# A change to a kernel

A Trainium2 kernel in raw Bass. Each change is traced through the code before it is run; then its result is given, and at the end why.

## The inputs

From the reference program:

~~~python
kernel_name = 'mk_macaron_d1_jaxref_r4_401141'
_drawn_inputs = setup_inputs
def setup_inputs(seed: int=0):
    np.random.seed(seed)
    _w = jnp.asarray
    def _L0_attn_setup():
        import jax, jax.numpy as jnp
        import numpy as np
        B, L, D, H = (2, 512, 256, 16)
        d = D // H
        key = jax.random.key(seed)
        ks = jax.random.split(key, 6)
        X = jax.random.normal(ks[0], (B, L, D), dtype=jnp.float32)
        scale = 0.02
        Wq = scale * jax.random.normal(ks[1], (D, D), dtype=jnp.float32)
        Wk = scale * jax.random.normal(ks[2], (D, D), dtype=jnp.float32)
        Wv = scale * jax.random.normal(ks[3], (D, D), dtype=jnp.float32)
        Wc = scale * jax.random.normal(ks[4], (D, D), dtype=jnp.float32)
        Ltri = scale * jax.random.normal(ks[5], (H, d, d), dtype=jnp.float32)
        return {'X': X, 'Wq': Wq, 'Wk': Wk, 'Wv': Wv, 'Wc': Wc, 'Ltri': Ltri}
    _L0_attn_in = _L0_attn_setup()
    def _L0_ffn_setup():
        import math
        import jax, jax.numpy as jnp
        import numpy as np
        TOP_K = 2
        CAP_FACTOR = 1.25
        CLAMP = 10000.0
        key = jax.random.key(seed)
        k1, k2, k3, k4, k5 = jax.random.split(key, 5)
        B, S, D, F, E = (4, 512, 256, 1024, 8)
        std = 0.02
        return {'x': jax.random.normal(k1, (B, S, D), dtype=jnp.float32), 'Wr': jax.random.normal(k2, (D, E), dtype=jnp.float32) * std, 'W1': jax.random.normal(k3, (E, D, F), dtype=jnp.float32) * std, 'W3': jax.random.normal(k4, (E, D, F), dtype=jnp.float32) * std, 'W2': jax.random.normal(k5, (E, F, D), dtype=jnp.float32) * std}
    _L0_ffn_in = _L0_ffn_setup()
    _d = {'L0_attn_X': _L0_attn_in['X'], 'L0_attn_Wq': _L0_attn_in['Wq'], 'L0_attn_Wk': _L0_attn_in['Wk'], 'L0_attn_Wv': _L0_attn_in['Wv'], 'L0_attn_Wc': _L0_attn_in['Wc'], 'L0_attn_Ltri': _L0_attn_in['Ltri'], 'L0_ffn_Wr': _L0_ffn_in['Wr'], 'L0_ffn_W1': _L0_ffn_in['W1'], 'L0_ffn_W3': _L0_ffn_in['W3'], 'L0_ffn_W2': _L0_ffn_in['W2']}
    _x0 = _d['L0_attn_X']
    _d['L0_attn_X'] = jax.random.normal(jax.random.fold_in(jax.random.key(seed), 1), (4, 2048, 256), dtype=_x0.dtype)
    del _x0
    return _d
def setup_inputs(seed=0):
    import zlib
    import numpy as np
    out = dict(_drawn_inputs(seed))
    spreads = {}
    factors = {'L0_attn_Wq': 3.036,
     'L0_attn_Wk': 2.973,
     'L0_attn_Wv': 3.026,
     'L0_attn_Wc': 2.998,
     'L0_attn_Ltri': 4.086,
     'L0_ffn_Wr': 12.063,
     'L0_ffn_W1': 3.937,
     'L0_ffn_W3': 3.898,
     'L0_ffn_W2': 3.884}
    for name, (base, spread) in spreads.items():
        noise = np.random.default_rng([zlib.crc32(name.encode()), seed]).standard_normal(out[name].shape)
        drawn = base * np.exp(spread * noise) if base else spread * noise
        out[name] = jnp.asarray(drawn.astype(out[name].dtype))
    for name, factor in factors.items():
        out[name] = (out[name] * factor).astype(out[name].dtype)
    return out
~~~

## The kernel

This version passes the check below. Parts that the changes do not touch are left out, as marked.

~~~python
from contextlib import ExitStack
import concourse.bass as bass
from concourse import mybir
F32 = mybir.dt.float32
F32R = mybir.dt.float32r
BF16 = mybir.dt.bfloat16
F16 = mybir.dt.float16
I32 = mybir.dt.int32
U32 = mybir.dt.uint32
ALU = mybir.AluOpType
ACT = mybir.ActivationFunctionType
AX_X = mybir.AxisListType.X
# ... lines 13 to 18 left out
F = 1024
KF = F // P
# ... lines 21 to 24 left out
BIG, SMALL = 4, 3
UPE = CAP // P
MIN_UNITS, GAP = 13, 15
MAX_BIG, MAX_SMALL, MAX_TILES = 3, 4, 6
RESULTS = {SMALL: (0, 2, 1), BIG: (0, 2, 3, 1)}
TAIL = 2 * BIG
SLOTS = E * CAP
WCOLS = KD * 2 * F + KF * D
W2AT = KD * 2 * F
PIECES = 12
PIECE = WCOLS // PIECES
QUAD = 4
# ... lines 37 to 48 left out
EPS = 1e-5
# ... lines 50 to 58 left out
MG = 8
NCH = T // P
CB = 2048 // P
MGS = NCH // MG
MQ = MG // QUAD
# ... lines 64 to 72 left out
def mm3(pe, out, a, b, first, last):
    pe.matmul(out, a[0], b[0], start=first, stop=False)
    pe.matmul(out, a[0], b[1], start=False, stop=False)
    return pe.matmul(out, a[1], b[0], start=False, stop=last)
# ... lines 77 to 85 left out
def inverse_root(dve, y, seed, v):
    dve.tensor_scalar(seed, v.bitcast(I32), 1, None, ALU.logical_shift_right)
    dve.drain()
    dve.tensor_scalar(y.bitcast(I32), seed, -1.0, RSQRT_SEED, ALU.mult, ALU.add)
    dve.drain()
    for _ in range(3):
        s = seed.bitcast(F32)
        dve.tensor_tensor(s, y, y, ALU.mult)
        dve.drain()
        dve.scalar_tensor_tensor(s, s, -0.5, v, ALU.mult, ALU.mult)
        dve.drain()
        dve.scalar_tensor_tensor(y, s, 1.5, y, ALU.add, ALU.mult)
        dve.drain()
class Norm:
    def __init__(self, m, name, n):
        self.n = n
        self.stats = m.sb(name + "_stats", [P, n, 6])
        self.mv = m.sb(name + "_mv", [P, n, 2])
        self.var = m.sb(name + "_var", [P, n])
        self.rstd = m.sb(name + "_rstd", [P, n])
        self.seed = m.sb(name + "_seed", [P, n], I32)
# ... lines 107 to 120 stand in the diff
                                 ALU.mult, ALU.mult).then_inc(done, 1)
class Router:
    def __init__(self, m, k, n, rank_bank, table_bank, rank_at=0):
        self.k, self.table_bank, self.rank_bank, self.RANK_AT = k, table_bank, rank_bank, rank_at
        self.ring = n // QUAD
        self.lg = m.sb("r_lg", [P, n, E])
        self.rest = m.sb("r_rest", [P, n, E])
        self.same = m.sb("r_same", [P, n, E])
        self.key = m.sb("r_key", [P, n, E])
        self.top = m.sb("r_top", [P, n, TOPK])
        self.left = m.sb("r_left", [P, n, TOPK])
# ... lines 132 to 174 left out
    def choose_made(self, dve, raw):
        n = raw.shape[1]
        dve.tensor_scalar(self.lg[:, 0:n], raw, -CLAMP, CLAMP, ALU.max, ALU.min)
        self.choose_top(dve, n)
    def choose_scaled(self, dve, raw, rstd):
        n = raw.shape[1]
        dve.tensor_tensor(self.lg[:, 0:n], raw, rstd.unsqueeze(2).broadcast_to([P, n, E]), ALU.mult)
# ... lines 182 to 200 left out
    def choose_top(self, dve, n):
        dve.drain()
        self.first_of(dve, self.lg[:, 0:n], 0)
        dve.scalar_tensor_tensor(self.rest[:, 0:n], self.oh[:, 0:n, 0, :], -TAKEN, self.lg[:, 0:n], ALU.mult, ALU.add)
        dve.drain()
        self.first_of(dve, self.rest[:, 0:n], 1)
        dve.tensor_tensor(self.chosen[:, 0:n], self.oh[:, 0:n, 0, :], self.oh[:, 0:n, 1, :],
                          ALU.add).then_inc(self.chosen_ready, 1)
    def weigh(self, act, g, n):
        act.wait_ge(self.diff_ready, g + 1)
        act.activation(self.exp[:, 0:n], self.diff[:, 0:n], ACT.Exp).then_inc(self.exp_ready, 1)
# ... lines 212 to 223 left out
    def place_first(self, dve, g, n):
        oh, ohpos = self.oh[:, 0:n], self.ohpos[:, 0:n]
        dve.wait_ge(self.rank_made, g + 1)
        dve.tensor_tensor(self.pos[:, 0:n], self.rank_out(n),
                          self.k.region[:].unsqueeze(1).broadcast_to([P, n, E]), ALU.add).then_inc(self.rank_read, 1)
        dve.tensor_reduce(self.more[:], self.chosen[:, 0:n].rearrange("p c e -> p e c"), AX_X, ALU.add)
        dve.drain()
        dve.tensor_tensor(self.seen[:], self.seen[:], self.more[:], ALU.add).then_inc(self.seen_ready, 1)
        dve.tensor_tensor(ohpos, oh, self.pos[:, 0:n].unsqueeze(2).broadcast_to([P, n, TOPK, E]), ALU.mult)
        dve.wait_ge(self.exp_ready, g + 1)
        dve.tensor_scalar(self.den[:, 0:n], self.exp[:, 0:n], 1.0, 1e-12, ALU.add, ALU.add)
        dve.drain()
        dve.tensor_reduce(self.slotf[:, 0:n], ohpos, AX_X, ALU.add)
        dve.reciprocal(self.prob[:, 0:n, 0], self.den[:, 0:n])
        dve.drain()
    def place_rest(self, dve, b, q, rows):
# ... lines 240 to 242 left out
        dve.scalar_tensor_tensor(self.rank[:, 0:n], self.left[:, 0:n], float(CAP), self.slotf[:, 0:n], ALU.mult, ALU.add)
# ... lines 244 to 252 left out
        dve.tensor_tensor(self.colf[b][:, 0:n], col, self.drop[:, 0:n], ALU.add).then_inc(self.placed, 1)
# ... lines 254 to 256 left out
        dve.tensor_tensor(rows, self.gates[:, 0:n, 0, :], self.gates[:, 0:n, 1, :], ALU.add).then_inc(self.gated, 1)
# ... lines 258 to 267 left out
    def pick_cols(self, dve, g, b, q, i):
        dve.wait_ge(self.placed, g + 1)
        wait(dve, self.tabled, q + 1 - self.ring)
        for c in range(QUAD):
            code = self.k.code[:, q * QUAD + c:q * QUAD + c + 1]
            for j in range(TOPK):
                ins = dve.tensor_scalar(self.picked_col[:, self.ring_at(q) + c, j, :], self.k.steps[:],
                                        self.colf[b][:, i * QUAD + c, j:j + 1], code, ALU.is_equal, ALU.mult)
        ins.then_inc(self.cols_ready, 1)
    def tabulate(self, pe, q, first, last):
# ... lines 278 to 282 left out
        for c in range(QUAD):
            for j in range(TOPK):
                ins = pe.matmul(self.table_bank[:, 0:SCOLS], self.picked_row[:, self.ring_at(q) + c, j, :],
                                self.picked_col[:, self.ring_at(q) + c, j, :],
                                start=(first and c == 0 and j == 0), stop=(last and c == QUAD - 1 and j == TOPK - 1))
        ins.then_inc(self.tabled, 1)
    def read_table(self, dve, marks, token):
# ... lines 290 to 296 left out
        dve.scalar_tensor_tensor(token[:, 0:SCOLS], self.codes[:], -float(CODE), self.unfilled[:], ALU.add,
                                 ALU.add).then_inc(self.slots_ready, 1)
# ... lines 299 to 302 left out
    def read_counts(self, dve):
        dve.wait_ge(self.count_made, 1)
        dve.tensor_scalar(self.lg[:, 0, :], self.rank_bank[:, self.RANK_AT:self.RANK_AT + E], float(CAP), float(P - 1),
                          ALU.min, ALU.add).then_inc(self.count_read, 1)
    def tiles(self, dve, table):
# ... lines 308 to 320 left out
        dve.tensor_tensor(units, units, odd, ALU.add)
        dve.drain()
        dve.tensor_scalar(oddi, units, 3.0, -2.0, ALU.mult, ALU.add)
# ... lines 324 to 328 left out
        dve.scalar_tensor_tensor(units, odd, -3.0, units, ALU.mult, ALU.add)
        dve.tensor_scalar(table.small[:], odd, 1.0, None, ALU.add)
        dve.drain()
        dve.tensor_scalar(units, units, -6.0, 0.25, ALU.add, ALU.mult)
        dve.drain()
        dve.tensor_copy(table.big[:], units)
        dve.scalar_tensor_tensor(count, odd, 2.0, units, ALU.add, ALU.add)
        dve.drain()
        dve.tensor_tensor_scan(scan, count, zero, 0.0, ALU.add, ALU.add)
# ... lines 338 to 340 left out
class Ahead:
    def __init__(self, m):
        self.xrow = m.sb("xrow", [P, BIG, DX])
        self.rows_loaded = [m.sem(f"rows_loaded{i}") for i in range(2)]
        self.x_first = [m.sem(f"x1_first{i}") for i in range(MG // 2)]
        self.x_loaded = [m.sem(f"x1_loaded{b}") for b in range(3)]
    def gather(self, pool, xn, token, phase):
        for sub in range(BIG):
            pool.indirect_dma_start(
                self.xrow[:, sub, :], None, xn, bass.IndirectOffsetOnAxis(ap=token[:, sub:sub + 1], axis=0),
                bounds_check=ROWS - 1, oob_is_err=True).then_inc(self.rows_loaded[phase], 16)
    def load_x1(self, sp, x1, x1_g):
        for i in range(MG // 2):
            sp.dma_start(x1[:, 0, 2 * i:2 * i + 2], x1_g[0][:, 2 * i:2 * i + 2]).then_inc(self.x_first[i], 16)
# ... lines 355 to 359 left out
class Setup:
# ... lines 361 to 422 left out
    def numbers(self, dve):
        k = self.k
        dve.wait_ge(self.masks0, 1)
        dve.tensor_scalar(k.experts_left[:], k.expert_i[:], -1.0, float(E), ALU.mult, ALU.add)
        dve.tensor_copy(k.region[:], k.region_i[:])
        dve.tensor_copy(k.steps[:], k.steps_i[:])
        dve.tensor_scalar(k.token[:], k.token[:], float(CODE), None, ALU.add)
        dve.tensor_scalar(k.spare_code[:], k.spare[:, 0:BIG], float(CODE), None, ALU.add)
# ... lines 431 to 492 left out
def load_expert(sp, w, e, raw, raw_loaded):
    w1, w3, w2 = w
    pick = (lambda t: t[e]) if isinstance(e, int) else (lambda t: t[bass.ds(e, 1)].rearrange("o a b -> (o a) b"))
    for q in range(PIECES):
        if q * PIECE < W2AT:
            kk, col = divmod(q * PIECE, 2 * F)
            src = pick(w1 if col < F else w3)[kk * P:(kk + 1) * P, col % F:col % F + PIECE]
            dst = piece(raw, q)
        else:
            row = (q * PIECE - W2AT) // D * P
            src = pick(w2)[row:row + PIECE // D * P, :].rearrange("(k p) d -> p k d", p=P)
            dst = piece(raw, q).rearrange("p (k d) -> p k d", d=D)
        sp.dma_start(dst, src).then_inc(raw_loaded[q], 16)
def wait_raw(eng, raw_loaded, n, q=None):
    if q is None:
        for q in range(PIECES):
            eng.wait_ge(raw_loaded[q], 16 * (n + 1))
    else:
        eng.wait_ge(raw_loaded[q], 16 * (n + 1))
def route_phase(nc, k, attention, x_in, xn_out, x1_out, out, slot_token, w, slot_a, raw, raw_loaded, ahead,
                tiles_out):
    with ExitStack() as ctx:
# ... lines 515 to 520 left out
        turn_banks = [m.ps(f"turn{i}") for i in range(2)]
# ... lines 522 to 536 left out
        w_low = m.sem("w_low")
# ... lines 538 to 541 left out
        x_g, x1_g, xn_g = (t[0:T, :].rearrange("(g c p) d -> g p c d", p=P, c=NB) for t in (x_in, x1_out, xn_out))
        def slot(b):
            return (b + 1) % RING
        def loads(b):
            return b // RING + (b % RING != 0)
        def chunks(g):
            return GROUPS[g][1] * NB
        def pair(g, p):
            return GROUPS[g][0] * NB // 2 + p
        def quad(g, i):
            return GROUPS[g][0] * NB // QUAD + i
        def quads(g):
# ... lines 554 to 560 stand in the diff
                    sp.dma_start(xin[:, slot(b)], x_g[b]).then_inc(x_loaded[slot(b)], 16)
                def next_load(b):
                    sp.wait_ge(xn_ready, NB // 2 * (b + 1))
                    load(b + RING)
                def store(b):
                    sp.dma_start(xn_g[b], xn[:, slot(b)]).then_inc(xn_stored[slot(b)], 16)
                for i in range(NB // 2):
                    sp.dma_start(xin[:, slot(0), 2 * i:2 * i + 2], x_g[0][:, 2 * i:2 * i + 2]).then_inc(x_first[i], 16)
                sp.wait_ge(wr_blank, 1)
                su.load_router(sp)
                load(1)
                load(2)
                su.load(sp)
                load(3)
                for g, (b, n) in enumerate(GROUPS):
                    for i in range(n):
                        if b + i + RING < BLOCKS:
                            next_load(b + i)
                    if g == 1:
                        load_expert(sp, w, 0, raw, raw_loaded)
# ... lines 581 to 588 stand in the diff
            def _(act):
                def norm_pair(g, p):
                    if p == 0:
                        act.wait_ge(n_ready, g + 1)
                    b = GROUPS[g][0] + 2 * p // NB
                    if 2 * p % NB == 0:
                        wait(act, xn_stored[slot(b)], 16 * (b // RING))
                    for c in (2 * p, 2 * p + 1):
                        ins = act.activation(at(xn, g, c)[:, 0:D], at(xin, g, c), ACT.Identity,
                                             scale=norm[g % 2].rstd[:, c:c + 1], bias=norm[g % 2].shift[:, c:c + 1])
                    ins.then_inc(xn_ready, 1)
# ... lines 600 to 616 left out
                def high_w(q):
                    wait_raw(act, raw_loaded, 0, q)
                    act.activation(piece(slot_a[:, 0], q), piece(raw, q), ACT.Copy).then_inc(w_high, 1)
# ... lines 620 to 636 left out
                for g in range(GR):
                    if g + 1 < GR:
                        front(g + 1, lambda: r.weigh(act, g, chunks(g)))
                    else:
                        r.weigh(act, g, chunks(g))
# ... lines 642 to 650 left out
            @block.vector
            def _(dve):
# ... lines 653 to 668 left out
                def low_w(q):
                    dve.wait_ge(w_high, q + 1)
                    dve.tensor_tensor(piece(slot_a[:, 1], q), piece(raw, q), piece(slot_a[:, 0], q).bitcast(F32),
                                      ALU.subtract).then_inc(w_low, 1)
# ... lines 673 to 684 left out
                for g in range(GR):
# ... lines 686 to 692 left out
                    for i in quads(g):
                        r.pick_cols(dve, g, g % 2, quad(g, i), i)
# ... lines 695 to 701 left out
                for q in range(LOW_BY_POOL, PIECES):
                    low_w(q)
                r.tiles(dve, tiles_out)
            @block.gpsimd
            def _(pool):
                su.make_masks(pool)
                pool.wait_ge(su.marks, 1)
                for g in range(GR - 1):
                    for i in quads(g):
                        r.pick_rows(pool, g, g % 2, quad(g, i), i)
                    if g >= 1:
                        for q in range(2 * g - 2, 2 * g):
                            pool.wait_ge(w_high, q + 1)
                            pool.tensor_tensor(piece(slot_a[:, 1], q), piece(raw, q), piece(slot_a[:, 0], q).bitcast(F32),
                                               ALU.subtract).then_inc(w_low, 1)
                pool.wait_ge(cleared, 16 * 3)
                for i in range(RING):
                    pool.wait_ge(xn_stored[i], 16 * (BLOCKS // RING))
                pool.wait_ge(r.slots_ready, 1)
                ahead.gather(pool, xn_out, slot_token, 0)
            @block.tensor
            def _(pe):
                def turn(g, p):
                    n = pair(g, p)
                    pe.wait_ge(xn_ready, n + 1)
                    wait(pe, xnT_ready, n - 1)
                    bank = turn_banks[n % 2]
                    for c in range(2):
                        for h in range(KD):
                            to = (h * 2 + c) * P
                            ins = pe.transpose(bank[:, to:to + P], at(xn, g, 2 * p + c)[:, h * P:(h + 1) * P], k.ident[:])
                    ins.then_inc(turned, 1)
                def logits(g, i):
                    q = quad(g, i)
# ... lines 736 to 752 left out
                def front(g):
                    pairs = chunks(g) // 2
                    for p in range(pairs):
                        turn(g, p)
# ... lines 757 to 793 left out
def expert_phase(nc, k, name, phase, xn, acc, slot_token, w, slot_a, raw, raw_loaded, ahead, table, loaded):
    with ExitStack() as ctx:
# ... lines 796 to 810 left out
        h = [m.sb("h_hi", [P, KF, WIDE], F32R), m.sb("h_lo", [P, KF, WIDE], F32R)]
# ... lines 812 to 828 left out
        y_made = m.sem("y_made")
# ... lines 830 to 834 left out
        w_low = m.sem("w_low")
        WORDS = 16 * BIG
        def counts(eng, e):
            return (eng.value_load(table.first[0:1, bass.ds(e, 1)], min_val=0, max_val=E * MAX_TILES),
                    eng.value_load(table.big[0:1, bass.ds(e, 1)], min_val=1, max_val=MAX_BIG),
                    eng.value_load(table.small[0:1, bass.ds(e, 1)], min_val=1, max_val=MAX_SMALL))
        def expert(eng, tile, e, s):
            f, big, small = counts(eng, e)
            tile(e, s, SMALL, True, e * UPE, f)
            with eng.Fori(0, big) as t:
                tile(e, s, BIG, False, e * UPE + SMALL + t * BIG, eng.snap(f + 1 + t))
            behind = eng.snap(f + 1 + big)
            at = eng.snap(e * UPE + SMALL + big * BIG)
            with eng.Fori(0, small) as t:
# ... lines 849 to 859 stand in the diff
                sp.wait_ge(w_low, PIECES * E)
                load_expert(sp, w, 0, raw, raw_loaded)
                wait_raw(sp, raw_loaded, loaded + E - 2)
                if phase == 0:
                    sp.wait_ge(w_low, PIECES * (E + 1))
                    sp.wait_ge(all_added, 1)
                    ahead.load_x1(sp, rows_of(raw), groups_of(acc))
            @block.gpsimd
            def _(pool):
                def gather(at, g):
                    wait_alone(pool, x_turned, KD * g + 2 * KD, k.passed)
# ... lines 871 to 874 left out
                def add(subs):
                    for sub in subs:
                        pool.indirect_dma_start(
                            acc, bass.IndirectOffsetOnAxis(ap=y_token[:, sub:sub + 1], axis=0),
                            yrow[:, sub, :], None, bounds_check=ROWS - 1, oob_is_err=True,
                            compute_op=ALU.add).then_inc(y_added, 16)
                def meta(g, adds):
                    if adds:
                        pool.wait_ge(y_added, WORDS * g - WORDS)
# ... lines 884 to 889 left out
                def hold(e, subs, at, g):
                    wait_alone(pool, held, g + 2, k.passed)
                    wait_alone(pool, x_loaded, WORDS * g + WORDS, k.passed)
# ... lines 893 to 896 left out
                def tile(e, subs, at, behind, g, adds=True):
                    hold(e, subs, at, g)
                    if adds:
                        wait_alone(pool, y_kept, BIG * g + BIG, k.passed)
                        add(range(BIG))
                    meta(g + 1, adds)
                    gather(behind, g)
                def expert(e, adds=True):
                    f, big, small = counts(pool, e)
                    at = e * UPE
                    tile(e, SMALL, at, at + SMALL if isinstance(e, int) else pool.snap(at + SMALL), f, adds)
                    with pool.Fori(0, big) as t:
                        own = pool.snap(at + SMALL + t * BIG)
                        tile(e, BIG, own, pool.snap(own + BIG), pool.snap(f + 1 + t))
                    number = pool.snap(f + 1 + big)
                    at_small = pool.snap(at + SMALL + big * BIG)
                    rest = pool.snap(at + UPE - at_small - small * SMALL)
                    with pool.Fori(0, small) as t:
                        own = pool.snap(at_small + t * SMALL)
                        last = pool.snap((t - small + MAX_SMALL + 1) // MAX_SMALL)
                        behind = nc.s_assert_within(
                            own + SMALL + last * rest, 0, SCOLS,
                            skip_runtime_bounds_check_because="counts are clamped: a column behind a tile, or the region's end")
                        tile(e, SMALL, own, pool.snap(behind), pool.snap(number + t))
# ... lines 921 to 933 left out
                add(range(BIG))
                pool.wait_ge(y_added, WORDS * n)
# ... lines 936 to 939 left out
                for sub, kept in zip(RESULTS[SMALL], (1, BIG - 1, BIG)):
                    wait_alone(pool, y_kept, BIG * n + BIG + kept, k.passed)
                    add((sub,))
                wait_alone(pool, y_added, WORDS * n + 16 * SMALL, k.passed)
                pool.nop().then_inc(all_added, 1)
                wait_alone(pool, x_loaded, WORDS * n + WORDS, k.passed)
            @block.tensor
            def _(pe):
                pe.nop().then_inc(x_turned, KD)
                pe.nop().then_inc(y_made, 1)
                def turn(n_loaded, subs=BIG):
                    pe.wait_ge(x_loaded, n_loaded)
                    for half in range(KD):
                        for sub in range(subs):
                            ins = pe.transpose(psx[:, half, sub * P:(sub + 1) * P],
                                               xrow[:, sub, half * P:(half + 1) * P], k.ident[:])
                        ins.then_inc(x_turned, 1)
                def tile(e, s, subs, first, at, g):
# ... lines 958 to 961 left out
                    def second(f, sub):
                        at = W2AT + f * D
                        own, bank = slice(sub * P, (sub + 1) * P), ybank[sub]
                        pe.matmul(bank[:].rearrange("p (u d) -> p u d", u=2), h[0][:, f, own],
                                  both[:, :, at:at + D], start=(f == 0), stop=False)
                        return pe.matmul(bank[:, D:2 * D], h[1][:, f, own], both[:, 0, at:at + D],
                                         start=False, stop=(f == KF - 1))
                    if first:
                        pe.wait_ge(w_low, PIECES * (e + 1))
                    pe.wait_ge(x_ready, g + 1)
                    for f in range(KF):
                        pe.wait_ge(hid_ready, KF * g + f + 1)
                        if f == 1:
                            pe.wait_ge(y_kept, BIG * g + 2 * BIG - 1)
                        for ps, base in ((ps1[f % 2], 0), (ps3[f % 2], F)):
                            for kk in range(KD):
                                ins = mm3(pe, ps[:, 0:n], wt(kk * 2 * F + base + f * P),
                                          (xT[0][:, kk, 0:n], xT[1][:, kk, 0:n]), kk == 0, kk == KD - 1)
                        ins.then_inc(h_made, 1)
                    turn(WORDS * g + 2 * WORDS)
                    pe.wait_ge(y_kept, BIG * g + 2 * BIG)
                    for f in range(KF - 1):
# ... lines 984 to 994 stand in the diff
                        ins.then_inc(y_made, 1)
                    for f in range(KF):
                        ins = second(f, 1)
                    ins.then_inc(y_made, 1 + BIG - subs)
                turn(16 * SMALL, SMALL)
                for e in range(E):
                    expert(pe, tile, e, e % 2)
            @block.scalar
            def _(act):
                def high_w(e, s, q):
                    wait_raw(act, raw_loaded, e + loaded - 1, q)
                    act.activation(piece(slots[1 - s][:, 0], q), piece(raw, q), ACT.Copy).then_inc(w_high, 1)
                def high_x(n, width=WIDE):
                    for half in range(KD):
                        act.wait_ge(x_turned, n + half)
                        act.activation(xT[0][:, half, 0:width], psx[:, half, 0:width], ACT.Copy).then_inc(x_high, 1)
                def tile(e, s, subs, first, at, g):
                    n = subs * P
                    if first:
                        act.wait_ge(y_made, BIG * g + 1)
                    for f in range(KF):
                        act.wait_ge(h_made, KF * g + f + 1)
                        act.wait_ge(hid_ready, KF * g + f + 1)
# ... lines 1018 to 1020 left out
                        act.wait_ge(hid_ready, KF * g + f + 3)
                        act.activation(h[0][:, f, 0:n], hid[:, f % 2, 0:n], ACT.Copy).then_inc(h_high, 1)
                    high_x(KD * g + 2 * KD + 1)
                    if first:
                        for q in range(KF, PIECES):
                            high_w(e, s, q)
                    act.wait_ge(y_meta, g + 3)
                    for i, sub in enumerate(RESULTS[subs]):
                        act.wait_ge(y_made, BIG * g + i + 2)
                        act.activation(yrow[:, sub, :], ybank[sub][:, 0:D], ACT.Copy,
                                       scale=y_weight[:, sub:sub + 1]).then_inc(y_scaled, 1 if sub != 1 else 1 + BIG - subs)
                high_x(KD + 1, SMALL * P)
                for e in range(E):
                    expert(act, tile, e, e % 2)
            @block.vector
            def _(dve):
                dve.nop().then_inc(hid_ready, 2)
                dve.nop().then_inc(w_low, PIECES)
                def low_w(e, s, q):
                    dve.wait_ge(w_high, PIECES * e + q + 1)
                    dve.tensor_tensor(piece(slots[1 - s][:, 1], q), piece(raw, q), piece(slots[1 - s][:, 0], q).bitcast(F32),
                                      ALU.subtract).then_inc(w_low, 1)
# ... lines 1043 to 1048 left out
                def tile(e, s, subs, first, at, g):
                    n = subs * P
                    for f in range(KF):
                        dve.wait_ge(gated, KF * g + f + 1)
                        dve.tensor_tensor(hid[:, f % 2, 0:n], ps3[f % 2][:, 0:n], gate[:, f % 2, 0:n],
                                          ALU.mult).then_inc(hid_ready, 1)
                        dve.wait_ge(h_high, KF * g + f + 1)
# ... lines 1056 to 1060 left out
                    if first:
                        for q in range(KF, PIECES):
                            low_w(e, s, q)
                    for i, sub in enumerate(RESULTS[subs]):
                        dve.wait_ge(y_scaled, BIG * g + i + 1)
                        ins = dve.scalar_tensor_tensor(yrow[:, sub, :], ybank[sub][:, D:2 * D], y_weight[:, sub:sub + 1],
                                                       yrow[:, sub, :], ALU.mult, ALU.add)
                        ins.then_inc(y_kept, 1 + BIG - subs if sub == subs - 1 else 1)
                low_x(1, SMALL * P)
                for e in range(E):
                    expert(dve, tile, e, e % 2)
def rows_of(raw):
    return raw[:].rearrange("p (b c d) -> p b c d", b=3, c=MG)
def groups_of(t):
    return t[0:T, :].rearrange("(g c p) d -> g p c d", p=P, c=MG)
def middle_phase(nc, k, x1_in, xn_out, x2_out, slot_token, raw, ahead, tiles_out):
    with ExitStack() as ctx:
        m = Memory(nc, ctx, "mi_")
        x1 = rows_of(raw)
        x2 = m.sb("x2", [P, 2, MG, D])
        xn2 = m.sb("xn2", [P, 2, MG, DX])
# ... lines 1082 to 1090 left out
        lgx = m.sb("lgx", [P, 2, MG, E])
        lgs = m.sb("lgs", [P, 2, MG, E])
        rsq = m.sb("rsq", [P, 2, MG])
        norm1 = [Norm(m, f"n1{b}", MG) for b in range(2)]
        norm2 = [Norm(m, f"n2{b}", MG) for b in range(2)]
        sc = m.ctx.enter_context(nc.psum_tensor("mi_sc", [P, 4, 512], F32))
        qk, xv, kv, yo = m.ps("qk"), m.ps("xv"), m.ps("kv"), m.ps("yo")
        r = Router(m, k, MG, xv, xv, rank_at=WV)
        tab = m.sb("tab", [P, SCOLS])
        x_first, x_loaded = ahead.x_first, ahead.x_loaded
        n1_ready = m.sem("n1_ready")
# ... lines 1102 to 1115 left out
        y_made = m.sem("y_made")
# ... lines 1117 to 1122 left out
        vzero = m.sem("vzero")
        tab_kept = m.sem("tab_kept")
        x1_g, x2_g, xn_g = (groups_of(t) for t in (x1_in, x2_out, xn_out))
        STEPS = range(-2, NCH + TAB + 1)
        def chunk(n):
            return 0 <= n < NCH
        def wait_x1(eng, g, c):
            if g == 0:
                if c % 2 == 0:
                    eng.wait_ge(x_first[c // 2], 16)
            elif c == 0:
# ... lines 1134 to 1140 stand in the diff
                    sp.dma_start(x1[:, g % 3], x1_g[g]).then_inc(x_loaded[g % 3], 16)
                load(1)
                load(2)
                for g in range(MGS):
                    sp.wait_ge(x2_ready, MG * (g + 1))
                    sp.dma_start(x2_g[g], x2[:, g % 2]).then_inc(x2_stored[g % 2], 16)
                    if g + 3 < MGS:
                        load(g + 3)
                    sp.wait_ge(xn2_made, MG * (g + 1))
                    sp.wait_ge(r.gated, g + 1)
                    sp.dma_start(xn_g[g], xn2[:, g % 2]).then_inc(xn2_stored[g % 2], 16)
                for b in range(2):
                    sp.wait_ge(x2_stored[b], 16 * (MGS // 2))
                    sp.wait_ge(xn2_stored[b], 16 * (MGS // 2))
            @block.gpsimd
            def _(pool):
                for b in range(3):
                    pool.memset(vpad[b][:], 0.0).then_inc(vzero, 1)
                for g in range(MGS - 1):
                    for i in range(MQ):
                        r.pick_rows(pool, g, g % 2, MQ * g + i, i)
                for b in range(2):
                    pool.wait_ge(xn2_stored[b], 16 * (MGS // 2))
                pool.wait_ge(r.slots_ready, 1)
                ahead.gather(pool, xn_out, slot_token, 1)
            @block.tensor
            def _(pe):
                def turn_x(n):
                    wait_x1(pe, *divmod(n, MG))
                    wait(pe, v_kept, n)
                    for half in range(KD):
                        ins = pe.transpose(xv[:, half * P:(half + 1) * P],
                                           x1[:, n // MG % 3, n % MG, half * P:(half + 1) * P], k.ident[:])
# ... lines 1174 to 1202 left out
                def attend(n):
# ... lines 1204 to 1216 left out
                    ins.then_inc(y_made, 1)
# ... lines 1218 to 1239 left out
                for n in STEPS:
                    g, c = divmod(n, MG)
                    if chunk(n + 2):
                        project_qk(n + 2)
                    if c == 3 and g >= 1:
                        r.ranks(pe, g - 1, MG)
                    if chunk(n + 2):
                        project_v(n + 2)
                    if chunk(n + 1):
                        scores(n + 1)
                    if c == TAB and g >= 1:
                        wait(pe, v_kept, min(n + 3, NCH))
                        if g == MGS:
                            pe.wait_ge(r.count_read, 1)
                        for i in range(MQ):
                            r.tabulate(pe, MQ * (g - 1) + i, i == 0, i == MQ - 1)
                    if chunk(n):
                        attend(n)
                        update(n)
                    if chunk(n + 2):
                        turn_k(n + 2)
                    if chunk(n + 3):
# ... lines 1262 to 1266 left out
                    if chunk(n):
                        project_out(n)
                    if n == NCH + COUNT:
                        r.count(pe, MGS)
            @block.scalar
            def _(act):
                def keep_x(n):
                    act.wait_ge(xt_made, n + 1)
                    act.activation(xT[n % 2][:], xv[:, 0:D].rearrange("p (a t) -> p a t", a=KD),
                                   ACT.Copy).then_inc(xT_ready, 1)
                def keep_k(n):
                    act.wait_ge(qk_made, n + 1)
                    act.activation(kT[n % 2][:], qk[:, D:2 * D].rearrange("p (a t) -> p a t", a=KD),
                                   ACT.Copy).then_inc(k_kept, 1)
                def keep_q(n):
                    q = qk[:, 0:D].rearrange("p (a t) -> p a t", a=KD)
                    act.activation(qeo[n % 2][:, :, 0, :], q, ACT.Copy, scale=k.even[:])
                    act.activation(qeo[n % 2][:, :, 1, :], q, ACT.Copy, scale=k.odd[:])
                    act.activation(qT[n % 3][:], q, ACT.Copy).then_inc(q_kept, 1)
# ... lines 1286 to 1293 stand in the diff
                    act.activation(lgx[:, g % 2, c, :], xv[:, D:WV], ACT.Copy).then_inc(v_kept, 1)
                def keep_y(n):
                    act.wait_ge(y_made, n + 1)
                    act.activation(yT[n % 2][:], yo[:, 0:D].rearrange("p (a t) -> p a t", a=KD),
                                   ACT.Copy).then_inc(yT_ready, 1)
                def keep_krow(n):
                    act.wait_ge(kr_made, n + 1)
                    act.activation(krow[n % 2][:], qk[:, 0:D], ACT.Copy).then_inc(kr_kept, 1)
                def norm_x2(g, c):
                    if c == 0:
                        act.wait_ge(n2_ready, g + 1)
                        wait(act, xn2_stored[g % 2], 16 * (g // 2))
                    act.activation(xn2[:, g % 2, c, 0:D], x2[:, g % 2, c, :], ACT.Identity,
                                   scale=norm2[g % 2].rstd[:, c:c + 1],
                                   bias=norm2[g % 2].shift[:, c:c + 1]).then_inc(xn2_made, 1)
                act.wait_ge(vzero, 3)
# ... lines 1310 to 1321 stand in the diff
                        keep_krow(n + 2)
                    if chunk(n + 3):
                        keep_x(n + 3)
# ... lines 1325 to 1330 stand in the diff
                    dve.wait_ge(sc_made, n + 1)
                    wait(dve, y_made, n - 1)
                    for i in range(4):
                        dve.tensor_tensor(prob[n % 2][:, i], sc[:, i, :].rearrange("p (h t) -> p h t", h=4),
                                          k.causal[:].unsqueeze(1).broadcast_to([P, 4, P]),
                                          ALU.mult).then_inc(prob_ready, 1)
                def keep_state(n):
                    if n % CB == CB - 1:
                        return
                    dve.wait_ge(kv_made, states(n) + 1)
                    wait(dve, y_made, n)
# ... lines 1342 to 1344 left out
                def add_out(n):
                    g, c = divmod(n, MG)
                    rstd = norm1[g % 2].rstd[:, c:c + 1]
                    dve.wait_ge(o_made, n + 1)
                    if c == 0:
                        wait(dve, x2_stored[g % 2], 16 * (g // 2))
                        wait(dve, xn2_made, MG * (g - 1))
                    dve.scalar_tensor_tensor(lgs[:, g % 2, c, :], yo[:, D:WV], rstd, lgx[:, g % 2, c, :],
                                             ALU.mult, ALU.add)
                    dve.scalar_tensor_tensor(x2[:, g % 2, c, :], yo[:, 0:D], rstd, x1[:, g % 3, c, :],
                                             ALU.mult, ALU.add).then_inc(x2_ready, 1)
# ... lines 1356 to 1364 stand in the diff
                    dve.wait_ge(x2_ready, n + 1)
                    norm2[g % 2].statistics(dve, x2[:, g % 2, c, :], c)
                def keep_table(g):
                    dve.wait_ge(r.tabled, MQ * (g + 1))
# ... lines 1369 to 1377 stand in the diff
                        wait(dve, v_kept, min(n + 3, NCH))
                        r.place_first(dve, g - 1, MG)
                    if chunk(n + 1):
                        mask(n + 1)
                    if n == NCH + COUNT:
                        r.read_counts(dve)
                    if c == TAB and g >= 1:
# ... lines 1385 to 1390 stand in the diff
                        r.choose_scaled(dve, lgs[:, (g - 1) % 2], norm2[(g - 1) % 2].rstd[:])
# ... lines 1392 to 1404 stand in the diff
                    if c == 4 and 0 <= g < MGS - 1:
                        moments_x1(g + 1)
                dve.drain()
                r.read_table(dve, tab[:], slot_token)
                r.tiles(dve, tiles_out)
class Constants:
    def __init__(self, m):
        self.ident = m.sb("ident", [P, P])
        self.before = m.sb("before", [P, P], BF16)
        self.ones = m.sb("ones", [P, P], BF16)
        self.causal = m.sb("causal", [P, P])
# ... lines 1416 to 1435 left out
def macaron(nc, x, wqT, wkT, wvT, wcT, wc, ltriT, wr, w1, w3, w2, out):
# ... lines 1437 to 1439 left out
    with ExitStack() as ctx:
# ... lines 1441 to 1443 left out
        raw_loaded = [m.sem(f"raw_loaded{q}") for q in range(PIECES)]
# ... lines 1445 to 1447 left out
        raw = m.sb("raw", [P, WCOLS])
        ahead = Ahead(m)
        route_phase(nc, k, attention, x, xn, x1, out, slot_token, weights, slot_a, raw, raw_loaded, ahead, tiles[0])
        expert_phase(nc, k, "e1_", 0, xn, x1, slot_token, weights, slot_a, raw, raw_loaded, ahead, tiles[0], 2)
        middle_phase(nc, k, x1, xn, out, slot_token, raw, ahead, tiles[1])
        expert_phase(nc, k, "e2_", 1, xn, out, slot_token, weights, slot_a, raw, raw_loaded, ahead, tiles[1], 2 + E)
# ... lines 1454 to 1475 left out
~~~

## The check

Each version is built for the chip and then run in the instruction-level simulator with its race detector on. The run must end, and the outputs must be finite and agree with the reference within bounds. A version can fail by a data race, a semaphore race, a deadlock, NaN or inf, wrong values, a read of memory that it has not written, or a refusal by the build. The simulator fills memory that was never written with NaN and refuses most reads of bytes that still belong to an earlier tile.

## Change 1, to the kernel above

~~~diff
--- before.py
+++ after.py
@@ -107,14 +107,14 @@
         self.shift = m.sb(name + "_shift", [P, n])
     def statistics(self, dve, src, c):
         dve.bn_stats(self.stats[:, c, :], src)
-    def deviation(self, dve, n):
-        dve.drain()
-        for c in range(n):
+    def deviation(self, dve, n, lo=0):
+        dve.drain()
+        for c in range(lo, n):
             dve.bn_aggr(self.mv[:, c, :], self.stats[:, c, :])
         dve.drain()
-        dve.tensor_scalar(self.var[:, 0:n], self.mv[:, 0:n, 1], EPS, None, ALU.add)
-        dve.drain()
-        inverse_root(dve, self.rstd[:, 0:n], self.seed[:, 0:n], self.var[:, 0:n])
+        dve.tensor_scalar(self.var[:, lo:n], self.mv[:, lo:n, 1], EPS, None, ALU.add)
+        dve.drain()
+        inverse_root(dve, self.rstd[:, lo:n], self.seed[:, lo:n], self.var[:, lo:n])
     def moments(self, dve, done, n):
         self.deviation(dve, n)
         dve.scalar_tensor_tensor(self.shift[:, 0:n], self.mv[:, 0:n, 0], -1.0, self.rstd[:, 0:n],
@@ -554,7 +554,7 @@
             return range(chunks(g) // QUAD)
         def at(t, g, c):
             return t[:, slot(GROUPS[g][0] + c // NB), c % NB]
-        with nc.Block() as block:
+        with nc.Block(no_gpsimd_drain=True) as block:
             @block.sync
             def _(sp):
                 def load(b):
@@ -581,8 +581,6 @@
                     sp.wait_ge(r.gated, g + 1)
                     for i in range(n):
                         store(b + i)
-                sp.wait_ge(w_low, PIECES)
-                load_expert(sp, w, 1, raw, raw_loaded)
                 for s in range(RING):
                     sp.wait_ge(xn_stored[s], 16 * (BLOCKS // RING))
             @block.scalar
@@ -849,11 +847,10 @@
                 tile(e, s, SMALL, False, at + t * SMALL, eng.snap(behind + t))
         def total(eng):
             return eng.value_load(table.first[0:1, E:E + 1], min_val=3 * E, max_val=E * MAX_TILES)
-        with nc.Block() as block:
+        with nc.Block(no_gpsimd_drain=True) as block:
             @block.sync
             def _(sp):
-                if loaded > 2:
-                    load_expert(sp, w, 1, raw, raw_loaded)
+                load_expert(sp, w, 1, raw, raw_loaded)
                 with sp.Fori(0, E - 2) as e:
                     sp.wait_ge(w_low, PIECES * (e + 2))
                     load_expert(sp, w, e + 2, raw, raw_loaded)
@@ -984,11 +981,13 @@
                         pe.wait_ge(h_ready, KF * g + f + 1)
                         second(f, 0)
                     pe.wait_ge(hid_ready, KF * g + KF + 2)
-                    for f in range(KF - 1):
+                    for f in range(2):
                         second(f, 2)
                     pe.wait_ge(h_ready, KF * g + KF)
-                    for sub in (0, 2):
-                        second(KF - 1, sub).then_inc(y_made, 1)
+                    second(KF - 1, 0).then_inc(y_made, 1)
+                    for f in range(2, KF):
+                        ins = second(f, 2)
+                    ins.then_inc(y_made, 1)
                     if subs == BIG:
                         for f in range(KF):
                             ins = second(f, 3)
@@ -1134,7 +1133,7 @@
                 eng.wait_ge(x_loaded[g % 3], 16 * (g // 3 + (g % 3 != 0)))
         def states(n):
             return (CB - 1) * (n // CB) + n % CB
-        with nc.Block() as block:
+        with nc.Block(no_gpsimd_drain=True) as block:
             @block.sync
             def _(sp):
                 def load(g):
@@ -1286,8 +1285,10 @@
                 def keep_v(n):
                     g, c = divmod(n, MG)
                     act.wait_ge(v_made, n + 1)
-                    if c == 0:
-                        act.wait_ge(n1_ready, g + 1)
+                    if n == 0:
+                        act.wait_ge(n1_ready, 1)
+                    if n == 2 or c == 0 and g >= 1:
+                        act.wait_ge(n1_ready, g + 2)
                     v = vpad[n % 3][:].rearrange("p i (u e) -> p i u e", e=HD)[:, :, 0:4:3, :]
                     act.activation(v, xv[:, 0:D].rearrange("p (i u e) -> p i u e", u=2, e=HD), ACT.Copy,
                                    scale=rsq[:, g % 2, c:c + 1])
@@ -1310,12 +1311,14 @@
                 keep_x(0)
                 for n in STEPS:
                     g, c = divmod(n, MG)
-                    if c == 2 and g >= 1:
-                        r.weigh(act, g - 1, MG)
                     if chunk(n + 2):
                         keep_k(n + 2)
-                        keep_v(n + 2)
-                        keep_q(n + 2)
+                        if n + 2 == 0:
+                            keep_q(n + 2)
+                            keep_v(n + 2)
+                        else:
+                            keep_v(n + 2)
+                            keep_q(n + 2)
                     if chunk(n):
                         keep_y(n)
                     if chunk(n + 2):
@@ -1325,6 +1328,8 @@
                     if 1 <= c <= 4 and g >= 1:
                         norm_x2(g - 1, 2 * c - 2)
                         norm_x2(g - 1, 2 * c - 1)
+                    if c == 2 and g >= 1:
+                        r.weigh(act, g - 1, MG)
             @block.vector
             def _(dve):
                 def mask(n):
@@ -1356,9 +1361,9 @@
                 def stats_x1(g, c):
                     wait_x1(dve, g, c)
                     norm1[g % 2].statistics(dve, x1[:, g % 3, c, :], c)
-                def moments_x1(g):
-                    norm1[g % 2].deviation(dve, MG)
-                    dve.tensor_tensor(rsq[:, g % 2, :], norm1[g % 2].rstd[:], norm1[g % 2].rstd[:],
+                def moments_x1(g, lo=0, hi=MG):
+                    norm1[g % 2].deviation(dve, hi, lo)
+                    dve.tensor_tensor(rsq[:, g % 2, lo:hi], norm1[g % 2].rstd[:, lo:hi], norm1[g % 2].rstd[:, lo:hi],
                                       ALU.mult).then_inc(n1_ready, 1)
                 def stats_x2(n):
                     g, c = divmod(n, MG)
@@ -1369,9 +1374,12 @@
                     dve.tensor_tensor(tab[:], tab[:], xv[:, 0:SCOLS], ALU.add).then_inc(tab_kept, 1)
                 r.start(dve)
                 dve.memset(tab[:], 0.0)
-                for c in range(MG):
+                for c in range(2):
                     stats_x1(0, c)
-                moments_x1(0)
+                moments_x1(0, 0, 2)
+                for c in range(2, MG):
+                    stats_x1(0, c)
+                moments_x1(0, 2, MG)
                 for n in STEPS:
                     g, c = divmod(n, MG)
                     if c == 3 and g >= 1:
@@ -1385,6 +1393,12 @@
                         keep_table(g - 1)
                     if chunk(n):
                         keep_state(n)
+                    last = g == MGS - 1
+                    if c in (5, 6) and last:
+                        r.pick_cols(dve, g - 1, (g - 1) % 2, MQ * (g - 1) + c - 5, c - 5)
+                    if chunk(n):
+                        add_out(n)
+                        stats_x2(n)
                     if c == 0 and g >= 1:
                         norm2[(g - 1) % 2].moments(dve, n2_ready, MG)
                     if c == 1 and g >= 1:
@@ -1392,13 +1406,10 @@
                     if c == 3 and g >= 1:
                         wait(dve, xn2_stored[(g - 1) % 2], 16 * ((g - 1) // 2))
                         r.place_rest(dve, (g - 1) % 2, MQ * (g - 1), xn2[:, (g - 1) % 2, :, D:DX])
-                    if c in (5, 6) and g >= 1:
+                    if c in (5, 6) and g >= 1 and not last:
                         r.pick_cols(dve, g - 1, (g - 1) % 2, MQ * (g - 1) + c - 5, c - 5)
                         if g == MGS:
                             r.pick_rows(dve, g - 1, (g - 1) % 2, MQ * (g - 1) + c - 5, c - 5)
-                    if chunk(n):
-                        add_out(n)
-                        stats_x2(n)
                     if c < 4 and 0 <= g < MGS - 1:
                         stats_x1(g + 1, 2 * c)
                         stats_x1(g + 1, 2 * c + 1)
~~~

### Trace

1. The hunks in order.
 - `deviation` gains `lo`; it touches `mv`, `var`, `rstd`, `seed` over `lo:n`.
 - The route block gets `no_gpsimd_drain=True`.
 - Route's SP loses `wait_ge(w_low, PIECES)` and the load of expert 1 into `raw`.
 - The expert block gets the same flag, and its SP now loads expert 1 in both phases.
 - PE `tile`: two of the bank 2 calls of `second` come first, then the last one of bank 0, then the other six of bank 2; `y_made`.
 - The middle block gets the flag.
 - `keep_v`: new `n1_ready` thresholds.
 - ACT: `keep_q(0)` goes before `keep_v(0)`, and `weigh` moves to the end of its step.
 - `moments_x1` takes `lo, hi`; group 0 is done in two parts.
 - DVE: `add_out`/`stats_x2` move ahead of moments, choice and placement; in the last group `pick_cols` precedes them.

2. `deviation`. `moments` still calls it with lo=0, so its ranges are unchanged. Group 0 first uses columns 0:2, then 2:8. Shapes match: `mv[:, 2:8, 1]` into `var[:, 2:8]`, six columns each. `stats` 2..7 are written before the second `deviation`, whose first act is `dve.drain()`. `inverse_root` ends in a drain before `rsq` reads `rstd`.

3. `n1_ready` counts. Part one gives 1, part two gives 2, group 1 (step n=4) gives 3, and group g gives g+2. `keep_v(0)` waits 1 and reads `rsq` column 0; `keep_v(1)` reads column 1, also from part one. `keep_v(2)` waits 0+2=2. `keep_v(8)` waits 3, and the last group waits MGS+1, the final count. `keep_v(8)` runs in ACT step 6, behind DVE step 4, so no cycle arises. While ACT reads columns 0:2, DVE writes 2:8: disjoint bytes. A hidden waiter on `n1_ready` cannot be checked.

4. `keep_q(0)` before `keep_v(0)`. `keep_q` needs `qk_made`, waited in `keep_k` just before. Could PE now see `q_kept` at 1 and read `vpad[0]` too early? `turn_x(1)` has `wait(pe, v_kept, n)` with n=1, and chunk 1 must be turned before it is projected; its call site is in left-out lines. That puts `keep_v(0)` before `attend(0)` at step 0 if the call follows the `chunk(n + 3)` test printed in the PE loop, as ACT's `keep_x(n + 3)` does.

5. `weigh` at the end of c==2. DVE meets `exp_ready` in `place_first` at c==3. ACT's step c==2 contains `keep_k/v/q(n+2)`, `keep_y(n)`, `keep_krow(n+2)`, `keep_x(n+3)` and two `norm_x2`. The last need `n2_ready`, raised in DVE step c==0. None needs DVE step 3, so the chain advances. The `diff_ready` increment is left out, but `choose_scaled` at c==1 is the only printed choice before it.

6. `add_out` ahead of `pick_cols`. Question: does PE need the columns before `project_out(n)` in the same step? `tabulate` stands before `project_out` at c==TAB, and TAB is hidden. The old DVE order settles it: `keep_table` at c==TAB waits `tabled >= MQ*g` and stands before `pick_cols` at c in (5,6). TAB equal to 5 or 6, or smaller, would already block, so TAB is 7. With 7, columns come in steps 5 and 6, and PE reads them in step 7. No cycle.

7. `add_out` ahead of moments at c==0. `o_made >= 8g+1` needs PE step 8g, fed by ACT `keep_y(8g)`; ACT meets `n2_ready` only in step 8g+1. `ranks` at c==3 needs `chosen_ready` from DVE step c==1, now behind `add_out(8g+1)`, which PE produced two steps earlier. `add_out(8g)` waits `xn2_made >= 8(g-1)`, completed at c==4 of group g-1.

8. Buffers of that move. `add_out(8g)` writes `lgs[g%2]` and `stats_x2(8g)` writes stats of `norm2[g%2]`; the late moments and choice read index `(g-1)%2`. `lgs` column 7 of group g-1 is followed by the drain in `deviation` before `choose_scaled`. `place_first` ends in a drain ahead of `place_rest`.

9. `last`. For g=MGS-1 `pick_cols` of group MGS-2 runs once, early; for g=MGS `last` is false, so the later branch does columns and rows. Its `tabled` threshold for i=0 is 2(g-1)-1, met by the previous group's tabulation. Each quad is picked exactly once.

10. PE `second`. Bank 2 gets f=0,1, then 2..7: eight matmuls, start at 0 and stop at 7. Bank 0 gets its f=7 after `h_ready >= KF*g+KF`, and that also covers bank 2. `y_made` rises for 0, then 2, as in `RESULTS`. TensorE matmuls complete in program order, and the two accumulation groups are in separate `ybank` entries, so neither start clears the other's bits.

11. Load counts. Route loads once (16), e1 loads expert 1 (32). `high_w(0)` waits `raw_loaded` index 1, i.e. 32. e1 makes E loads in all: 1 + (E-2) + 1, total E+1; `wait_raw(loaded+E-2)` asks 16*(E+1). In e2 the next load gives 16*(E+2), what e=0 asks with loaded=2+E. Consistent.

12. The removed `w_low` wait. Its neighbours: Pool and DVE subtract from `raw` into `slot_a[:, 1]`, all twelve pieces. The new e1 load overwrites `raw` with no semaphore in between, so only the block end orders it. DVE and ACT drain there. Pool loses a drain through the flag. Its last subtraction is followed by waits and four indirect DMAs, none of which waits on `w_low`. The Trainium skill's PSUM page says that an increment on a sequencer instruction is no completion signal, while one on a drain is.

13. So the question is whether the barrier at the block's end still covers Pool compute. Barriers of this library are described as drain plus wait on all five engines, which would make the barrier a completion point without the extra drain. The block's exact exit is not printed, so this remains the open spot. If the barrier did not cover Pool, `raw` and low `slot_a` pieces would be a race.

14. Other Pool work across block ends. The `vpad` memsets are waited by `act.wait_ge(vzero, 3)`, the table adds by `y_added`, and the prefetch gathers carry `rows_loaded`, which outlives the block. Row picks feed tabulation; their waits are partly left out.

15. Weighing: deadlock, counts and accumulation all close. The riskiest access is the e1 load of expert 1 over `raw` after Pool's subtractions, closed only by the all-engine barrier between blocks. The forecast is a pass, with a data race there as the main alternative.

Verdict before the run: it passes the check (chance of passing: 66 in 100).

### Result

The version failed with a semaphore race.

~~~text
SemaphoreRace: PE (I-2824) waits for semaphore $113 c_rows_loaded0 >= 48, which can be met by Pool (I-1343) (incremented it to 16), Pool (I-1346) (incremented it to 32), Pool (I-1349) (incremented it to 48) and also by Pool (I-1346) (incremented it to 32), Pool (I-1349) (incremented it to 48), Pool (I-1352) (incremented it to 64): on hardware the wait may pass after either.
~~~

## Trying a fix

The message sets PE's wait for `rows_loaded0` >= 48 against four Pool increments, reaching 16, 32, 48 and 64. They are likely the four DMAs of `ahead.gather(pool, xn_out, slot_token, 0)`, each adding 16; the wait is `turn(16 * SMALL, SMALL)`, 16*3. By the message the first three can meet it, but so can the last three. Route's `no_gpsimd_drain=True` set this off: without the drain, the gathers can be in flight when the expert block starts. The middle block leaves phase 1 the same way. PE must count all four, 16*BIG = `WORDS`. One line in the shared `expert_phase` serves both phases and keeps the flag. The `y_added` wait for `WORDS * n + 16 * SMALL` counts exactly three adds after a full wait, so it stands.

~~~diff
--- before.py
+++ after.py
@@ -996,5 +996,5 @@
                         ins = second(f, 1)
                     ins.then_inc(y_made, 1 + BIG - subs)
-                turn(16 * SMALL, SMALL)
+                turn(WORDS, SMALL)
                 for e in range(E):
                     expert(pe, tile, e, e % 2)
~~~

At 64 every prefetched column is counted. The next gather first needs `x_turned` at 2*KD, hence this turn, so its increments are ordered after the wait; `turn(WORDS * g + 2 * WORDS)` then asks 128 for g=0, unchanged. No deadlock arises, as all four gathers are issued before the block. The remaining risk is a fault hidden so far: expert 1's load over `raw` after Pool's subtractions, ordered only by the block's exit barrier. Chance of passing: 84 in 100.

The patched version failed with a data race.

~~~text
RaceCondition: Single-core race (core 0)
WRITE(c_raw) without proper synchronization with prior op READ(c_raw) which is Pool instruction #140, but this WRITE is only synchronized with Pool instructions through #139. The current op is SDMA packets on HWDGE queue of SP (qSPDynamicHW) engines 0,1,2,3,4,5,6,7,8,9,10,11,12,13,14,15 (#43 on engine 0).
Prior Instruction I-1332 :  PL TensorTensor wait:S[r1_w_high]>=5 out=[dt.float32r@c_wa_set+8192:[[12288, 128], [1, 512]]] in=[dt.float32@c_raw_set+2048:[[6144, 128], [1, 512]], dt.float32@c_wa_set+2048:[[12288, 128], [1, 512]]] op=AluOpType.subtract  update:S[r1_w_low]++1
[cut]
~~~

### A second try, on top of the first

The semaphore race is gone; a second fault it hid now shows. SP's DMA overwrites `raw` without being ordered after Pool instruction #140, I-1332, which subtracts from `raw` at element 2048: piece 4, since `PIECE` is 6144/12 = 512. The rest is cut. The write is likely `load_expert(sp, w, 1, raw, raw_loaded)` at the expert block's start. Steps 12 and 13 left this open: the diff dropped route's `sp.wait_ge(w_low, PIECES)`, and under `no_gpsimd_drain=True` the block's exit does not cover that subtraction. The new block's `w_low` starts from a DVE nop, so it cannot guard PE's read of Pool's low pieces in `slot_a` either. Waiting in route, before the exit barrier, orders SP and, through the barrier, the others; the load stays moved.

~~~diff
--- before.py
+++ after.py
@@ -582,4 +582,5 @@
                     for i in range(n):
                         store(b + i)
+                sp.wait_ge(w_low, PIECES)
                 for s in range(RING):
                     sp.wait_ge(xn_stored[s], 16 * (BLOCKS // RING))
~~~

`w_low` reaches 12 only when every piece is subtracted, by Pool or DVE, so the wait counts all increments. Neither engine needs anything that SP issues after it, so no deadlock arises; the kernel before the change had the same wait. In the middle block the printed Pool work has semaphore waiters. What remains is Pool compute in left-out lines, whose bytes a later block may reuse without the drain; that is less likely than a pass. Chance of passing: 83 in 100.

The patched version passed the check.

The run confirms that both reported races are gone; the patched version was not run on a chip. The patch cures both faults: each wait now counts every increment it depends on. PE gives up starting before the fourth gather lands; the moved load and all three flags stay. "the printed Pool work has semaphore waiters" rests partly on left-out lines, those of the row picks. No run tested the `w_low` wait without the `turn` change.

## Why change 1 failed

DMAs that share a semaphore and are in flight together can fill each other's count, so, unless something else has ordered them, a wait for less than the full sum does not prove that any one of them landed; the message shows this, and the Trainium skill's DMA page backs it. Before the change, likely the Pool drain at the block's end held the barrier until all four gathers had finished.

The second rule is in the second message: a DMA may overwrite bytes only when it is ordered after the completion of the last read of them. Route's own `w_low` wait supplied that order before the change.

A chip could be harmed by the first fault too (not run). Eight SDMA engines done with four gathers and eight with two also sum to 48, while parts of `xrow[:, 2]` are stale.

The trace in hindsight. Step 14 went wrong. It passed the gathers with "the prefetch gathers carry `rows_loaded`, which outlives the block". That the semaphore survives was taken as proof that its wait is sound; the threshold was never compared with the total. `for sub in range(BIG)` with 16 each and `turn(16 * SMALL, SMALL)`, beside the new flag, showed a partial wait on DMAs that could still be in flight. Step 15 repeated the error with "deadlock, counts and accumulation all close": the count of `rows_loaded` had not been checked.

Step 13 considered "drain plus wait on all five engines" for this block's end, which no printed line shows for `nc.Block`. The second run shows that with the flag the block's end did not order Pool's subtraction before the load. So step 15's "closed only by the all-engine barrier between blocks" was false as well: that barrier did not close the access.

The suspicion in steps 12 and 13, Pool's subtractions against the e1 load over `raw`, was therefore right, and the forecast named it as the main alternative to a pass. It showed only after the semaphore race was mended. A slip without effect on the result: step 10 counts "eight matmuls" for bank 2, but they are eight calls of `second`, each of which issues two matmuls. The patched version puts the dropped wait for `PIECES` counts back in route and leaves the load in the expert block.

To carry over. When a change drops the drain at a block's end, list every DMA and every Pool instruction still in flight there. Compare each later wait on a DMA's semaphore with the sum of all increments in flight: a wait for three of four gathers on one semaphore does not prove that any one of them has landed. Keep a completion wait for each Pool read or write whose bytes a later block overwrites, unless something else already orders the two.
